# Decoder layer with latent self-attention, cross-attention and a mixture of experts

A Trainium2 kernel in raw Bass, and a series of changes to it. Each change is traced through the code, then its result is given.

The kernel runs one decoder layer on 512 tokens in two sequences of 256: rotary self-attention over a latent, cross-attention to a context of 512 keys per sequence, then a shared expert and eight routed experts. Each engine has its own unrolled instruction stream, and named semaphores alone order the streams. In cross-attention, 16 units each form a query in PSUM bank 5 or 6; ScalarE writes its rounded part to one of five slots of `QA`, and VectorE writes the remainder to `QB`. TensorE multiplies both with `KA` and `KB`, first for the row maxima in banks 0 and 1, and two trips later for the exponentials in banks 2 and 3. GpSimd clears the maxima rows of `QB`, sums the probabilities of every unit but the last and issues the expert weight loads.

## The inputs

The reference program's inputs, by name, type and shape:

~~~text
x: float32 [2, 256, 256]
ctx_512: float32 [2, 512, 64]
L0_attn_Wq_down: float32 [64, 256]
L0_attn_bq_down: float32 [64]
L0_attn_Wkv_down: float32 [64, 256]
L0_attn_bkv_down: float32 [64]
L0_attn_Wq_up: float32 [128, 64]
L0_attn_bq_up: float32 [128]
L0_attn_Wk_up: float32 [128, 64]
L0_attn_bk_up: float32 [128]
L0_attn_Wv_up: float32 [256, 64]
L0_attn_bv_up: float32 [256]
L0_attn_Wo: float32 [256, 256]
L0_attn_bo: float32 [256]
L0_xattn_Wq: float32 [2048, 256]
L0_xattn_w_kc_q: float32 [16, 128, 192]
L0_xattn_w_kc_kv: float32 [16, 128, 64]
L0_xattn_W_qr: float32 [16, 192, 64]
L0_xattn_W_kr: float32 [16, 64, 64]
L0_xattn_Wo: float32 [256, 2048]
L0_ffn_gate: float32 [8, 256]
L0_ffn_expert_bias: float32 [8]
L0_ffn_w1: float32 [8, 128, 256]
L0_ffn_w2: float32 [8, 256, 128]
L0_ffn_w3: float32 [8, 128, 256]
L0_ffn_shared_w1: float32 [128, 256]
L0_ffn_shared_w2: float32 [256, 128]
L0_ffn_shared_w3: float32 [128, 256]
~~~

## The kernel

This version passes the check below. Parts that the changes do not touch are left out, as marked.

~~~python
from contextlib import ExitStack
import concourse.bass as bass
from concourse import mybir
F32 = mybir.dt.float32
F32R = mybir.dt.float32r
BF16 = mybir.dt.bfloat16
ACT = mybir.ActivationFunctionType
ALU = mybir.AluOpType
AX = mybir.AxisListType
P = 128
D = 256
T = 512
NT = T // P
SEQ = 256
NH = 16
HD = 16
NQUAD = NH // 4
NPAIR = NH // 2
LK = 512
DC = 64
NKC = LK // P
NE = 8
EPS = 1e-5
KROWS = 3 * HD
NUNIT = 2 * NPAIR
NGRP = 2 * NQUAD
ALAG = 2
PK = 776
LATE_STACKS = [(0, 3), (1, 0), (1, 1), (1, 2)]
def product_slots():
    slots = {}
    for p in range(NPAIR):
        fast = p < 4
        i, j = (p // 2, 2 * (p % 2)) if fast else (p - 2, 1)
        for step, q, at in [("E", p + 2, j), ("M", p, j if fast else j + 1), ("G", p + 1, j + 1 if fast else j + 2)]:
            if q < NPAIR:
                slots.setdefault((i, at), []).append((step, q))
    return slots
PRODUCTS = product_slots()
SH = 792
LAG = 2
NQ = 2 * LAG + 1
JOBS = ([(0, -1)] + [(0, e) for e in range(4)] + [(1, -1)] + [(0, e) for e in range(4, NE)]
        + [(1, e) for e in range(NE)])
LAST0 = 9
def decoder_layer(nc, xT_in, pk_in, rope_in, spread_in, wE_in, wcT_in, wq_in, bv_up, xn_in, bo, wop_in, wu_in, sh_in,
                  kv_in, w13_in, w2_in, out):
    stack = ExitStack()
    with stack:
        def sb(name, shape, dt=F32, scope=stack):
            return scope.enter_context(nc.sbuf_tensor(name, shape, dt))
        def sem(name):
            return stack.enter_context(nc.semaphore(name))
        cx = ExitStack()
        lat = sb("lat", [P, T], scope=cx)
        rtmp = sb("rtmp", [P, 2, 2, T], scope=cx)
        pk = sb("pk", [P, PK], scope=cx)
        spread_f = sb("spread_f", [P, 4 * P], scope=cx)
        busy = sb("busy", [P, 2 * P], BF16, scope=cx)
        cx.close()
        probs = sb("probs", [P, 2, NKC, 512])
        ident = sb("ident", [P, P])
        ones64 = sb("ones64", [P, DC])
        eps_col = sb("eps_col", [P, 1])
# ... lines 65 to 71 left out
        U_sb = sb("U_sb", [P, NPAIR, D])
        kv_dup = sb("kv_dup", [P, 2 * NKC, 2, DC])
        KA = sb("KA", [P, 2 * LK], F32R)
        KB = sb("KB", [DC + 4, 2 * LK], F32R)
# ... lines 76 to 99 left out
        CT = sb("CT", [P, NQUAD, T], scope=early)
        CN = sb("CN", [P, NQUAD, T], scope=early)
# ... lines 102 to 113 left out
        QS = sb("QS", [P, NPAIR, T], F32R, scope=early)
        KS = sb("KS", [P, NPAIR, T], F32R, scope=early)
# ... lines 116 to 146 left out
        QA = sb("QA", [P, NQ, 2, SEQ], F32R, scope=late)
        QB = sb("QB", [DC + 4, NQ, 2, SEQ], F32R, scope=late)
# ... lines 149 to 154 left out
        ps = stack.enter_context(nc.psum_tensor("ps", [P, 8, 512], F32))
# ... lines 156 to 213 left out
        kvT_sb = sem("kvT_sb")
        kvT_lo = sem("kvT_lo")
        xbo = sem("xbo")
        proj_ps = [sem(f"proj_ps{k}") for k in range(2)]
        r_sb = [sem(f"r_sb{k}") for k in range(3)]
        st_sb = [sem(f"st_sb{k}") for k in range(3)]
        mv_sb = [sem(f"mv_sb{k}") for k in range(3)]
        ve_sb = [sem(f"ve_sb{k}") for k in range(3)]
        rstd_sb = [sem(f"rstd_sb{k}") for k in range(3)]
        norm_sb = [sem(f"norm_sb{k}") for k in range(3)]
        nT_ps = [sem(f"nT_ps{k}") for k in range(2)]
        nT_sb = [sem(f"nT_sb{k}") for k in range(2)]
        q_ps = sem("q_ps")
        qhi_sb = sem("qhi_sb")
        qlo_sb = sem("qlo_sb")
        qzero = sem("qzero")
        xmax_ps = sem("xmax_ps")
        xmax_sb = sem("xmax_sb")
        xmhi_sb = sem("xmhi_sb")
        xmsplit_sb = sem("xmsplit_sb")
        xmT_ps = sem("xmT_ps")
        xm_sb = sem("xm_sb")
        xexp_ps = sem("xexp_ps")
        xexp_sb = sem("xexp_sb")
        xadd_sb = sem("xadd_sb")
        xlast_sb = sem("xlast_sb")
        xsum_done = sem("xsum_done")
        xpv_done = sem("xpv_done")
        xrcp_sb = sem("xrcp_sb")
        ctxn_sb = sem("ctxn_sb")
        const2 = sem("const2")
# ... lines 245 to 261 left out
        def _(sp):
# ... lines 263 to 266 left out
            def product_weights(g):
                pairs, hs = slice(2 * g, 2 * g + 2), slice(4 * g, 4 * g + 4)
                sp.dma_start(wE[:, pairs, :], wE_in[:, pairs, :]).then_inc(ld_wg[g], 16)
                sp.dma_start(wcT[:, hs], wcT_in[:, hs]).then_inc(ld_wg[g], 16)
                sp.dma_start(wq[:, hs, :], wq_in[:, hs, :]).then_inc(ld_wg[g], 16)
# ... lines 272 to 290 left out
        def _(pool):
            g = nc.gpsimd
            pool.dma_start(kvp[:], kv_in).then_inc(ld_kv, 16)
            g.memset(ident[:], 0.0).then_inc(consts, 1)
            pool.wait_ge(consts, 1)
            g.affine_select(out=ident[:], in_=ident[:], pattern=[[-1, P]], compare_op=ALU.not_equal, fill=1.0,
# ... lines 297 to 323 left out
            for b in range(2):
                bs = slice(NKC * b, NKC * b + NKC)
                H = DC // 2
                g.tensor_tensor(kv_tmp[:, bs, 0:H], kv_raw[:, bs, H:DC], kvs_sb[:, :, 0:H], ALU.mult).then_inc(kv_rot, 1)
# ... lines 328 to 341 left out
                g.tensor_tensor(x_nat[:, t, :], x_nat[:, t, :], bo_row[:], ALU.add).then_inc(xbo, 1)
            def reciprocal_root(k, t):
                pool.wait_ge(mv_sb[k], t + 1)
                g.tensor_tensor(rstd[:, k, t, 0:1], mv[:, k, t, 1:2], eps_col[:], ALU.add).then_inc(ve_sb[k], 1)
                pool.wait_ge(ve_sb[k], t + 1)
                g.tensor_tensor(rstd[:, k, t, 1:2], rstd[:, k, t, 0:1], mhalf[:], ALU.pow).then_inc(rstd_sb[k], 1)
            pool.wait_ge(consts, 7)
            for t in range(2):
                reciprocal_root(0, t)
            pool.wait_ge(M_out, NPAIR)
            pool.wait_ge(U_out, NPAIR // 2)
            def blank_maxima(n):
                pool.wait_ge(q_ps, n + 1)
                g.memset(QB[DC:DC + 4, n % NQ, :, :].bitcast(F32), 0.0).then_inc(qzero, 1)
                pool.wait_ge(qzero, n + 1)
            blank_maxima(0)
            blank_maxima(1)
            g.memset(pick_f[:], 0.0).then_inc(pick_set, 1)
            for part in range(2):
                pool.wait_ge(pick_set, part + 1)
                g.affine_select(out=pick_f[:], in_=pick_f[:], pattern=[[-1, NE]], compare_op=ALU.not_equal, fill=1.0,
                                base=-NE * part, channel_multiplier=1).then_inc(pick_set, 1)
            pool.wait_ge(pick_set, 3)
            g.tensor_copy(pick[:], pick_f[:].unsqueeze(2).broadcast_to([P, NE, P])).then_inc(pick_set, 1)
            g.memset(gate_rows[:].bitcast(F32), 0.0).then_inc(pick_set, 1)
            pool.wait_ge(exp_sb, 4 * NGRP)
            pool.dma_start(w13T[:], w13_in).then_inc(ld_moe, 16)
            pool.dma_start(w2T[:], w2_in).then_inc(ld_moe, 16)
            g.memset(before[:], 1.0).then_inc(const2, 1)
            pool.wait_ge(const2, 1)
            g.affine_select(out=before[:], in_=before[:], pattern=[[1, NE], [-1, NE]], compare_op=ALU.is_gt, fill=0.0,
                            base=0, channel_multiplier=0).then_inc(const2, 1)
            for n in range(NUNIT + LAG - 1):
                m = n - LAG
                if m >= 0:
                    s = m % 2
                    pool.wait_ge(xexp_sb, NKC * m + 2)
                    if m >= 2:
                        pool.wait_ge(xsum_done, m - 1)
                    g.tensor_tensor(psums[:, s, :], probs[:, s, 0, :], probs[:, s, 1, :], ALU.add).then_inc(xadd_sb, 1)
                    for kc in range(2, NKC):
                        pool.wait_ge(xexp_sb, NKC * m + kc + 1)
                        pool.wait_ge(xadd_sb, 3 * m + kc - 1)
                        g.tensor_tensor(psums[:, s, :], psums[:, s, :], probs[:, s, kc, :], ALU.add).then_inc(xadd_sb, 1)
                if n + 2 < NUNIT:
                    if m >= 0:
                        pool.wait_ge(xadd_sb, 3 * m + 3)
                    else:
                        pool.wait_ge(const2, 2)
                    blank_maxima(n + 2)
                if n in (3, 4):
                    reciprocal_root(0, n - 1)
                if n == NPAIR + LAG + 3:
                    reciprocal_root(1, 0)
                if n == NPAIR + LAG + 4:
                    reciprocal_root(1, 1)
            reciprocal_root(1, 2)
            reciprocal_root(1, 3)
            def scaled(k):
                pool.wait_ge(gates_sb, k // 2 + 1)
                e = 4 * (k // 2) + 2 + k % 2
                g.tensor_tensor(xe[:, 1, e], x2T[:, :, SEQ:2 * SEQ], gates[:, k, :].unsqueeze(1).broadcast_to([P, 2, SEQ]),
                                ALU.mult).then_inc(xe_pool, 1)
            scaled(0)
            scaled(1)
            scaled(2)
# ... lines 408 to 410 left out
        def up_bank(q):
            return 4 + q % 3
        def gates_bank(b, v):
            return (7, 6)[v % 2] if b == 0 else (7, 1)[v % 2]
        def xe_ready(b, e):
            if b == 0:
                return xe_dve, e + 1
            k = 2 * (e // 4) + e % 2 + 1
            return (xe_pool, k) if e // 2 % 2 else (xe_dve, NE + k)
        def query_bank(n):
            return 5 if n == 1 else 6
        @block.tensor
        def _(pe):
            def bank(k):
                return ps[:, k, :]
            def keep_busy(count, k):
                for _ in range(count):
                    pe.matmul(ps[:, k, 0:2 * P], busy[:, 0:P], busy[:], start=True, stop=True)
            pe.wait_ge(busy_set, 1)
            keep_busy(20, 0)
            pe.wait_ge(ld_x, 16)
            pe.wait_ge(ld_pk, 16)
            for c in range(2):
                mm = pe.matmul(bank(4), WdT[:, c, :], xT[:, c, :], start=(c == 0), stop=(c == 1))
            mm.then_inc(lat_ps, 1)
            keep_busy(6, 0)
            pe.wait_ge(lat_sb, 1)
            for swap in range(2):
                for kq in range(2):
                    rows = slice(DC * kq, DC * kq + DC)
                    pe.matmul(bank(4 + 2 * kq + swap), WuT[rows, swap, :], lat[rows, :], start=True, stop=True).then_inc(up_ps, 1)
            def values(t0):
                if t0 == 0:
                    pe.wait_ge(half_sb, 1)
                else:
                    pe.wait_ge(v_sb, 1)
                for k in range(2):
                    t = t0 + k
                    mm = pe.matmul(ps[:, 4, k * D:k * D + D], lat[0:DC, t * P:(t + 1) * P], WvT, start=True, stop=True)
                mm.then_inc(v_ps, 1)
            def stack_tiles(n, qs, first_bank):
                half, kq = n // 2, n % 2
                pe.wait_ge(hi_sb, n + 1)
                pe.wait_ge(lo_sb, n + 1)
                for part, src in enumerate([dhi, dlo]):
                    for k, q in enumerate(qs):
                        rows = slice(32 * q, 32 * q + 32)
                        mm = pe.matmul(bank(first_bank + k), spread[rows, kq, part, :], src[rows, kq, half, :], start=(part == 0),
                                       stop=(part == 1), tile_position=(32 * q, 0))
                mm.then_inc(stack_ps, 1)
# ... lines 461 to 493 left out
            def attn_maxT(i):
                if i == 0:
                    pe.wait_ge(consts, 2)
                pe.wait_ge(mpad_sb, i + 1)
                pe.wait_ge(M_out, 2 if i == 0 else min(NPAIR, i + 3))
                for pr in range(2):
                    for u in range(2):
                        mm = pe.transpose(ps[:, 7, pr * SEQ + u * P:pr * SEQ + (u + 1) * P], mpad[:, i % 2, u, pr, :], ident[:])
                mm.then_inc(mT_ps, 1)
            def attn_exp(i, pr):
                b, g = i // NQUAD, i % NQUAD
                n = 2 * i + pr
                if pr == 0:
                    pe.wait_ge(mT_sb, i + 1)
                if n >= 1:
                    pe.wait_ge(exp_sb, 2 * n)
                for kc in range(2):
                    for par in range(2):
                        r = slice(64 * par, 64 * par + KROWS + 2)
                        mm = pe.matmul(ps[:, 2 + par, kc * SEQ:(kc + 1) * SEQ],
                                       KS[r, 2 * g + pr, b * SEQ + kc * P:b * SEQ + (kc + 1) * P],
                                       QS[r, 2 * g + pr, b * SEQ:(b + 1) * SEQ], start=True, stop=True)
                mm.then_inc(exp_ps, 1)
# ... lines 517 to 530 left out
            def attn_sum(i):
                b, g = i // NQUAD, i % NQUAD
                if i == 0:
                    pe.wait_ge(consts, 7)
                pe.wait_ge(ct_sb, i + 1)
                pe.matmul(ps[:, 4, SEQ:2 * SEQ], sel[:], CT[:, g, b * SEQ:(b + 1) * SEQ], start=True, stop=True).then_inc(sum_ps, 1)
            def attn_proj(t, o, gs):
                pe.wait_ge(cn_sb, NQUAD * (t // 2 + 1))
                if t == 0:
                    pe.wait_ge(ld_wop, 16)
                for g in gs:
                    mm = pe.matmul(o, CN[:, g, t * P:(t + 1) * P], WoPT[:, g, :], start=(g == 0), stop=(g == NQUAD - 1))
                if NQUAD - 1 in gs:
                    mm.then_inc(proj_ps[0], 1)
            def normed_T(k, src, t, bank_no):
                pe.wait_ge(norm_sb[k], t + 1)
                for c in range(2):
                    mm = pe.transpose(ps[:, bank_no, c * P:(c + 1) * P], src[:, t, c * P:(c + 1) * P], ident[:])
                mm.then_inc(nT_ps[k], 1)
# ... lines 550 to 596 left out
            def step_U(v, o):
                pe.wait_ge(ld_wu[v], 16)
                for p in range(2):
                    for k in range(2):
                        h = 4 * v + 2 * p + k
                        mm = pe.matmul(o[DC * k:DC * k + DC, p * D:(p + 1) * D], wu[:, h, D:D + DC], wu[:, h, 0:D],
                                       start=True, stop=True)
                mm.then_inc(U_ps, 1)
# ... lines 605 to 655 left out
            def query(n):
# ... lines 657 to 662 left out
                    pe.wait_ge(nT_sb[0], 4)
                if n >= 2:
                    pe.wait_ge(qlo_sb, 2 * n)
                if n >= 3:
                    pe.wait_ge(xm_sb, 2 * (n - 2))
                for c in range(2):
                    mm = pe.matmul(ps[:, query_bank(n), 0:SEQ], M_sb[:, c, p, :], x1T[:, c, b * SEQ:(b + 1) * SEQ], start=(c == 0), stop=(c == 1))
                mm.then_inc(q_ps, 1)
            def xmax(n, r):
                b = n // NPAIR
                hh, qt = r // 2, r % 2
                u = 4 * n + r
                s = n % NQ
                if r == 0:
                    pe.wait_ge(qzero, n + 1)
                    pe.wait_ge(qhi_sb, 4 * n + 4)
                    pe.wait_ge(qlo_sb, 2 * n + 2)
                if u >= 2:
                    pe.wait_ge(xmax_sb, u - 1)
                q = slice(qt * P, qt * P + P)
                o = bank(u % 2)
                pe.matmul(o, QA[:, s, hh, q], KA[:, b * LK:(b + 1) * LK], start=True, stop=False)
                pe.matmul(o, QB[:, s, hh, q], KB[:, b * LK:(b + 1) * LK],
                          start=False, stop=True).then_inc(xmax_ps, 1)
            def xmaxT(n):
                pe.wait_ge(xmsplit_sb, n + 1)
                pe.wait_ge(qlo_sb, 2 * min(NUNIT, n + 3))
                if n >= 1:
                    pe.wait_ge(xm_sb, 2 * n)
                for qt in range(2):
                    mm = pe.transpose(ps[0:4, 6, qt * P:(qt + 1) * P],
                                      xmsplit[:, n % 4, qt, :, :].rearrange("p h s -> p (h s)"), ident[:])
                mm.then_inc(xmT_ps, 1)
            def xexp(n, kc):
                b = n // NPAIR
                u = NKC * n + kc
                s = n % NQ
                if kc == 0:
                    pe.wait_ge(xm_sb, 2 * n + 2)
                if u == 0:
                    pe.wait_ge(exp_sb, 4 * NGRP)
                if u >= 2:
                    pe.wait_ge(xexp_sb, u - 1)
                k0 = b * LK + kc * P
                o = bank(2 + u % 2)
                pe.matmul(o, KA[:, k0:k0 + P], QA[:, s, :, :], start=True, stop=False)
                pe.matmul(o, KB[:, k0:k0 + P], QB[:, s, :, :], start=False, stop=True).then_inc(xexp_ps, 1)
            def xsum(n):
                if n == NUNIT - 1:
                    pe.wait_ge(xlast_sb, NKC - 1)
                else:
                    pe.wait_ge(xadd_sb, 3 * n + 3)
                for hh in range(2):
                    mm = pe.matmul(ps[DC * hh:DC * hh + DC, 4 + n % 2, SEQ:2 * SEQ], ones64[:],
                                   psums[:, n % 2, hh * SEQ:(hh + 1) * SEQ], start=True, stop=True)
                mm.then_inc(xsum_done, 1)
            def xpv(n, kc):
                b = n // NPAIR
                pe.wait_ge(xexp_sb, NKC * n + kc + 1)
                if kc == 0 and n < 2:
                    pe.wait_ge(sums_sb, NGRP)
# ... lines 724 to 730 left out
            def out_proj(t, p):
                o = ps[:, 7, 0:SEQ] if t < 2 else ps[:, t - 2, 0:SEQ]
                pe.wait_ge(ctxn_sb, NPAIR * (t // 2) + p + 1)
                if t == 1 and p == 0:
                    pe.wait_ge(r_sb[1], 1)
                if t >= 2 and p == 0:
                    pe.wait_ge(xmax_sb, 4 * NUNIT)
                    pe.matmul(o, ident[:], x1[:, t, :], start=True, stop=False)
                mm = pe.matmul(o, ctxn[:, p, t * P:(t + 1) * P], U_sb[:, p, :], start=(p == 0 and t < 2), stop=(p == NPAIR - 1))
                if p == NPAIR - 1:
                    mm.then_inc(proj_ps[1], 1)
# ... lines 742 to 750 left out
            def gates_T(b, o):
                pe.wait_ge(route[b], 9)
                for u in range(2):
                    mm = pe.transpose(o[0:2 * NE, u * P:(u + 1) * P], ghl[:, 2 * b + u, :].bitcast(F32), ident[:])
                mm.then_inc(rows_ps, 1)
            def spread_gates(b, v):
                pe.wait_ge(rows_sb, b + 1)
                if b == 0 and v == 0:
                    pe.wait_ge(pick_set, 5)
                if b == 0 and v == 1:
                    pe.wait_ge(xm_sb, 2 * NUNIT)
                if b == 1 and v == 0:
                    pe.wait_ge(xe_dve, NE)
                if b == 1 and v == 1:
                    pe.wait_ge(nT_sb[1], NT)
                if b == 0 and v >= 2:
                    pe.wait_ge(xe_dve, 2 * v - 2)
                if b == 1 and v == 2:
                    pe.wait_ge(xe_dve, NE + 2)
                if b == 1 and v == 3:
                    pe.wait_ge(gates_sb, 1)
                for k in range(2):
                    mm = pe.matmul(ps[:, gates_bank(b, v), k * SEQ:(k + 1) * SEQ], pick[:, 2 * v + k, :], gate_rows[:, b, :],
                                   start=True, stop=True)
                mm.then_inc(gates_ps, 1)
            def base_rows(b, u):
                pe.matmul(ps[:, 2 + b, u * D:(u + 1) * D], ident[:], x2[:, 2 * b + u, :], start=(u == 0), stop=False,
                          skip_group_check=True)
            def up(q):
                b, e = JOBS[q]
                if q < 2:
                    pe.wait_ge(ctxn_sb, NUNIT - 1 + q)
# ... lines 783 to 788 left out
                if e >= 0:
                    sem_, count = xe_ready(b, e)
                    pe.wait_ge(sem_, count)
                for w in range(2):
                    for c in range(2):
                        if e < 0:
                            lhsT, rhs = sw13T[:, w, c, :], x2T[:, c, b * SEQ:(b + 1) * SEQ]
                        else:
                            lhsT, rhs = w13T[:, e, w, c, :], xe[:, b, e, c, :]
                        mm = pe.matmul(ps[:, up_bank(q), w * SEQ:(w + 1) * SEQ], lhsT, rhs, start=(c == 0), stop=(c == 1))
                mm.then_inc(up_done, 1)
            def down(q):
                b, e = JOBS[q]
                pe.wait_ge(hid_sb, q + 1)
                for u in range(2):
                    o = ps[:, 2 + b, u * D:(u + 1) * D]
                    if e < 0:
                        mm = pe.matmul(o, hsh[:, b, u * P:(u + 1) * P], sw2T, start=False, stop=False,
                                       skip_group_check=True)
                    else:
                        mm = pe.matmul(o, hid[:, q % 3, u * P:(u + 1) * P], w2T[:, e, :], start=False,
                                       stop=(e == NE - 1), skip_group_check=True)
                mm.then_inc(down_done, 1)
            query(0)
            query(1)
            for n in range(NUNIT + LAG):
                for r in range(4):
                    if n == 0 and r % 2 == 0:
                        attn_exp(NGRP - 1, r // 2)
                    if n < 3 and r == 0:
                        attn_sum(NGRP - 3 + n)
                    if n < NUNIT:
                        xmax(n, r)
                    if LAG <= n < NUNIT + LAG:
                        xexp(n - LAG, r)
                    if n < 2 and r == 2:
                        attn_pv(NGRP - 2 + n)
                    if n in (3, 4) and r < 2:
                        if n == 3 and r == 0:
                            pe.wait_ge(mT_sb, NGRP)
                        if n == 4 and r == 0:
                            pe.wait_ge(r_sb[0], 3)
                        attn_proj(n - 1, ps[:, 7, 0:D], (2 * r, 2 * r + 1))
                    if n == 5 and r in (1, 3):
                        if r == 1:
                            pe.wait_ge(r_sb[0], NT)
                        else:
                            pe.wait_ge(nT_sb[0], 3)
                        normed_T(0, x1, 2 + r // 2, 7)
# ... lines 838 to 850 left out
                    if n == NUNIT:
                        out_proj(2, r)
                        out_proj(3, r)
                    if n == NUNIT and r == 2:
                        gates_T(0, ps[:, 7, 0:SEQ])
                    if n == NUNIT and r == 3:
                        spread_gates(0, 0)
                    if n == NUNIT + 1 and r == 1:
                        out_proj(2, 4)
                        out_proj(3, 4)
                        spread_gates(0, 1)
                    if n == NUNIT + 1 and r == 3:
                        out_proj(2, 5)
                        out_proj(3, 5)
                        spread_gates(0, 2)
                    if r == 1 and 1 <= n <= NUNIT:
                        xmaxT(n - 1)
                    if r == 3 and n + 2 < NUNIT:
                        query(n + 2)
                if n >= LAG + 1:
                    for kc in range(NKC):
                        xpv(n - LAG - 1, kc)
                    xsum(n - LAG - 1)
            spread_gates(0, 3)
            for kc in range(NKC):
                xpv(NUNIT - 1, kc)
            xsum(NUNIT - 1)
            out_proj(2, 6)
            out_proj(3, 6)
            up(0)
            pe.wait_ge(xexp_sb, NKC * NUNIT)
            base_rows(0, 0)
            out_proj(2, 7)
# ... lines 884 to 905 left out
            down(5)
            for q in range(8, len(JOBS)):
                up(q)
                down(q - 2)
# ... lines 910 to 915 left out
        def _(act):
# ... lines 917 to 923 left out
            def half_out(kq):
                act.wait_ge(lo_sb, kq + 1)
                a.activation(dense[:, kq, 0, :], ps[:, 4 + 2 * kq, :], ACT.Identity,
                             bias=bias_u[:, 2 * kq:2 * kq + 1]).then_inc(half_sb, 1)
            def stack_out(kq, count, pairs, first_bank):
                act.wait_ge(stack_ps, count)
                src = ps[:, first_bank:first_bank + 2, :]
                if kq == 0:
                    a.activation(KS[:, pairs, :], src, ACT.Identity, bias=one_rows).then_inc(stack_act, 1)
                else:
                    a.activation(QS[:, pairs, :], src, ACT.Copy).then_inc(stack_act, 1)
            def rotated_hi(kq):
                act.wait_ge(rot_sb, kq + 1)
                a.activation(dhi[:, kq, 1, :], dense[:, kq, 1, :], ACT.Copy).then_inc(hi_sb, 1)
            half_out(0)
            stack_out(0, 1, slice(0, 2), 0)
            half_out(1)
            stack_out(1, 2, slice(0, 2), 0)
            def attn_exp(i, pr):
                n = 2 * i + pr
                act.wait_ge(exp_ps, n + 1)
                if pr == 0 and i >= 2:
                    act.wait_ge(pv_done, i - 1)
                for par in range(2):
                    a.activation(probs[:, i % 2, 2 * pr + par, :], ps[:, 2 + par, :], ACT.Exp, scale=0.25).then_inc(exp_sb, 1)
            def attn_sums_out(i):
                act.wait_ge(sum_ps, i + 1)
                if i >= 1:
                    act.wait_ge(rcp_sb, i)
                a.activation(sums[:], ps[:, 4, SEQ:2 * SEQ], ACT.Copy).then_inc(sums_sb, 1)
            def step_E(p):
                act.wait_ge(E_ps, p + 1)
                if p >= 2:
                    act.wait_ge(G_ps, p - 1)
                a.activation(E_sb[:, p % 2].rearrange("p a b -> p (a b)"), ps[0:96, 5, 0:2 * P], ACT.Copy).then_inc(E_out, 1)
            def step_G(p):
                act.wait_ge(G_ps, p + 1)
                if p >= 2:
                    act.wait_ge(M_ps, p - 1)
                a.activation(G_sb[:, p % 2, :], ps[:, 6, 0:P], ACT.Copy).then_inc(G_out, 1)
            def step_M(p):
                act.wait_ge(M_ps, p + 1)
                a.activation(M_sb[:, :, p, :], ps[:, 7, 0:D].rearrange("p (c m) -> p c m", c=2), ACT.Copy).then_inc(M_out, 1)
            def step_U(v, o):
                act.wait_ge(U_ps, v + 1)
                a.activation(U_sb[:, 2 * v:2 * v + 2, :].rearrange("p a b -> p (a b)"), o, ACT.Copy).then_inc(U_out, 1)
            def context_T(b):
                ks = slice(b * LK, (b + 1) * LK)
                act.wait_ge(kvT_ps, b + 1)
                a.activation(KA[:, ks], ps[:, 4, :], ACT.Copy).then_inc(kvT_sb, 1)
                if b == 0:
                    act.wait_ge(ones_ready, 1)
                act.wait_ge(kvT_sb, 2 * b + 1)
                a.activation(KB[0:DC, ks], KA[0:DC, ks].bitcast(F32), ACT.Copy).then_inc(kvT_sb, 1)
            def attn_ct(i):
                b, g = i // NQUAD, i % NQUAD
                act.wait_ge(pv_done, i + 1)
                a.activation(CT[:, g, b * SEQ:(b + 1) * SEQ], ps[:, 4, 0:SEQ], ACT.Copy).then_inc(ct_sb, 1)
            def normed_T(k, dst, t, bank_no):
                act.wait_ge(nT_ps[k], t + 1)
                a.activation(dst[:, :, t * P:(t + 1) * P], ps[:, bank_no, 0:D].rearrange("p (c q) -> p c q", c=2),
                             ACT.Copy).then_inc(nT_sb[k], 1)
            step_E(0)
            step_E(1)
            step_G(0)
            for i in range(NGRP + 1):
                for j in range(4):
                    if i == 0 and j in (1, 2):
                        rotated_hi(j - 1)
                    if (i, j) == LATE_STACKS[0]:
                        stack_out(0, 3, slice(4, 6), 2)
                    if (i, j) == LATE_STACKS[2]:
                        stack_out(1, 5, slice(4, 6), 2)
                    if i >= ALAG and j % 2 == 0:
                        attn_exp(i - ALAG, j // 2)
# ... lines 999 to 1004 left out
                    for step, p in PRODUCTS.get((i, j), []):
                        if step == "E":
                            step_E(p)
                        elif step == "M":
                            step_M(p)
                        else:
                            step_G(p)
                    if i == 6 and j == 1:
                        step_U(0, ps[:, 5, :])
                    if i == 7 and j == 1:
                        step_U(1, ps[:, 5, :])
                    if i == 8 and j < 2:
                        step_U(2 + j, ps[:, j, :])
                    if i == 8 and j >= 2:
                        normed_T(0, x1T, j - 2, 8 - j)
            def query_hi(n):
                act.wait_ge(q_ps, n + 1)
                for rows in range(2):
                    for hh in range(2):
                        h = slice(DC * hh, DC * hh + DC)
                        o = h if rows == 0 else slice(DC * (1 - hh), DC * (1 - hh) + DC)
                        a.activation(QA[o, n % NQ, hh, :], ps[h, query_bank(n), 0:SEQ], ACT.Copy).then_inc(qhi_sb, 1)
            def xexp(n, kc):
                u = NKC * n + kc
                act.wait_ge(xexp_ps, u + 1)
                if kc == 0 and n >= 2:
                    act.wait_ge(xpv_done, n - 1)
                    act.wait_ge(xadd_sb, 3 * n - 3)
                a.activation(probs[:, n % 2, kc, :], ps[:, 2 + u % 2, :], ACT.Exp).then_inc(xexp_sb, 1)
            def gate_exp(b, o):
                act.wait_ge(gate_ps, b + 1)
                a.activation(gexp[:, 2 * b:2 * b + 2].rearrange("p a b -> p (a b)"), o[:, 0:2 * NE], ACT.Tanh,
                             scale=0.5).then_inc(gexp_sb, 1)
            def gates_T(b, o):
                act.wait_ge(rows_ps, b + 1)
                if b == 0:
                    act.wait_ge(pick_set, 5)
                a.activation(gate_rows[0:2 * NE, b, :], o[0:2 * NE, 0:SEQ], ACT.Copy).then_inc(rows_sb, 1)
            def gates_out(v):
                act.wait_ge(gates_ps, 6 if v == 1 else 7)
                a.activation(gates[:, v - 1:v + 1, :].rearrange("p k q -> p (k q)"), ps[:, gates_bank(1, v), :],
                             ACT.Copy).then_inc(gates_sb, 1)
            def silu(q):
                act.wait_ge(up_done, q + 1)
                if q >= 3:
                    act.wait_ge(hid_sb, q - 2)
                a.activation(sil[:, q % 3, :], ps[:, up_bank(q), 0:SEQ], ACT.Silu).then_inc(sil_sb, 1)
            def maxima_rows(n):
                act.wait_ge(xmT_ps, n + 1)
                for hh in range(2):
                    a.activation(QB[DC:DC + 4, n % NQ, hh, :], ps[0:4, 6, 0:SEQ], ACT.Copy,
                                 scale=own_rows[0:4, hh:hh + 1]).then_inc(xm_sb, 1)
            act.wait_ge(mask_set, 3)
            query_hi(0)
# ... lines 1059 to 1099 left out
        def _(dve):
# ... lines 1101 to 1104 left out
            def half_lo(kq):
                dve.wait_ge(hi_sb, kq + 1)
                v.scalar_tensor_tensor(out=dlo[:, kq, 0, :], in0=ps[:, 4 + 2 * kq, :], scalar=bias_u[:, 2 * kq:2 * kq + 1],
                                       in1=dhi[:, kq, 0, :].bitcast(F32), op0=ALU.add, op1=ALU.subtract).then_inc(lo_sb, 1)
            def sine(kq):
                if kq == 0:
                    dve.wait_ge(ld_rope, 16)
                dve.wait_ge(up_ps, 2 + kq + 1)
                v.scalar_tensor_tensor(out=rtmp[:, kq, 0, :].rearrange("p (b t) -> p b t", b=2),
                                       in0=ps[:, 5 + 2 * kq, :].rearrange("p (b t) -> p b t", b=2),
                                       scalar=bias_u[:, 2 * kq + 1:2 * kq + 2],
                                       in1=rope[:, 1:2, :].broadcast_to([P, 2, SEQ]), op0=ALU.add, op1=ALU.mult).then_inc(rot_sin, 1)
            def rotated_lo(kq):
                dve.wait_ge(hi_sb, 2 + kq + 1)
                v.tensor_tensor(dlo[:, kq, 1, :], dense[:, kq, 1, :], dhi[:, kq, 1, :].bitcast(F32),
                                ALU.subtract).then_inc(lo_sb, 1)
            def stack_out(kq, count, pairs):
                dve.wait_ge(stack_ps, count)
                if kq == 0:
                    v.tensor_scalar(KS[:, pairs, :], ps[:, 2:4, :], one_rows, None, ALU.add).then_inc(stack_dve, 1)
                else:
                    v.tensor_copy(QS[:, pairs, :], ps[:, 2:4, :]).then_inc(stack_dve, 1)
# ... lines 1127 to 1141 left out
            def context_lo(b):
                ks = slice(b * LK, (b + 1) * LK)
                dve.wait_ge(kvT_sb, 2 * b + 1)
                v.tensor_tensor(KA[DC:P, ks], ps[DC:P, 4, :], KA[DC:P, ks].bitcast(F32), ALU.subtract).then_inc(kvT_lo, 1)
# ... lines 1146 to 1154 left out
            def norm_stats(k, t, src, base):
                if k < 2:
                    dve.wait_ge(proj_ps[k], t + 1)
                else:
                    dve.wait_ge(down_done, LAST0 + 1 if t < 2 else len(JOBS))
                if base is not None:
                    v.tensor_tensor(resid[:, t, :], src, base[:, t, :], ALU.add).then_inc(r_sb[k], 1)
# ... lines 1162 to 1166 left out
            def norm_apply(k, t, dst, src=None):
                dve.wait_ge(rstd_sb[k], t + 1)
                v.tensor_scalar(dst[:, t, :], resid[:, t, :] if src is None else src, mv[:, k, t, 0:1], rstd[:, k, t, 1:2], ALU.subtract,
                                ALU.mult).then_inc(norm_sb[k], 1)
            def attn_max(i, pr):
                dve.wait_ge(max_ps, 2 * i + pr + 1)
                if pr == 0 and i >= 2:
                    dve.wait_ge(mpad_sb, i - 1)
                v.tensor_reduce(mneg[:, i % 2, :, 2 * pr:2 * pr + 2].rearrange("p u h -> p h u"),
                                ps[:, 0:2, :].rearrange("p h (u k) -> p h u k", u=2), AX.X, ALU.max,
                                negate=True).then_inc(max_sb, 1)
            def max_split(i):
                dve.wait_ge(max_sb, 2 * i + 2)
# ... lines 1180 to 1188 left out
            def max_rows(i):
                b, g = i // NQUAD, i % NQUAD
                dve.wait_ge(mT_ps, i + 1)
                q = QS[:, 2 * g:2 * g + 2, b * SEQ:(b + 1) * SEQ]
                v.tensor_tensor(q, ps[:, 7, :].rearrange("p (s q) -> p s q", s=2), q.bitcast(F32), ALU.add).then_inc(mT_sb, 1)
            for i in range(NGRP + 1):
                for j in range(4):
# ... lines 1196 to 1203 left out
                    if (i, j) == LATE_STACKS[1]:
                        stack_out(0, 4, slice(6, 8))
                    if (i, j) == LATE_STACKS[3]:
                        stack_out(1, 6, slice(6, 8))
                    if i < NGRP and j == 2:
                        max_split(i)
                    if i >= ALAG + 2 and j == 0:
                        attn_norm(i - ALAG - 2)
                    if i in (2, 3) and j == 1:
                        context_lo(i - 2)
                    if i == NGRP - 1 and j >= 2:
                        if j == 2:
                            dve.wait_ge(xbo, NT)
                        norm_stats(0, j - 2, ps[:, 8 - j, 0:D], x_nat)
                    if i == NGRP and j >= 2:
                        norm_apply(0, j - 2, x1)
            def query_lo(n):
                for hh in range(2):
                    dve.wait_ge(qhi_sb, 4 * n + 4)
                    h = slice(DC * hh, DC * hh + DC)
                    v.tensor_tensor(QB[0:DC, n % NQ, hh, :], ps[h, query_bank(n), 0:SEQ], QA[h, n % NQ, hh, :].bitcast(F32),
                                    ALU.subtract).then_inc(qlo_sb, 1)
            def xmax(n, r):
                u = 4 * n + r
                hh, qt = r // 2, r % 2
                dve.wait_ge(xmax_ps, u + 1)
                v.tensor_reduce(xmneg[:, n % 4, qt, hh:hh + 1], ps[:, u % 2, :], AX.X, ALU.max,
                                negate=True).then_inc(xmax_sb, 1)
            def xmax_split(n):
                dve.wait_ge(xmax_sb, 4 * n + 4)
                if n >= 4:
                    dve.wait_ge(xmT_ps, n - 3)
                v.tensor_copy(xmhi[:, n % 4], xmneg[:, n % 4]).then_inc(xmhi_sb, 1)
                dve.wait_ge(xmhi_sb, n + 1)
                v.tensor_copy(xmsplit[:, n % 4, :, :, 0], xmhi[:, n % 4].bitcast(F32))
                v.tensor_tensor(xmsplit[:, n % 4, :, :, 1], xmneg[:, n % 4], xmhi[:, n % 4].bitcast(F32),
                                ALU.subtract).then_inc(xmsplit_sb, 1)
            def xrecip(n):
                dve.wait_ge(xsum_done, n + 1)
                dve.wait_ge(xpv_done, n + 1)
                if n >= 2:
                    dve.wait_ge(ctxn_sb, n - 1)
                v.reciprocal(xrcp[:, n % 2, :], ps[:, 4 + n % 2, SEQ:2 * SEQ]).then_inc(xrcp_sb, 1)
            def xnorm(n):
                b, p = n // NPAIR, n % NPAIR
                dve.wait_ge(xrcp_sb, n + 1)
                v.tensor_tensor(ctxn[:, p, b * SEQ:(b + 1) * SEQ], ps[:, 4 + n % 2, 0:SEQ], xrcp[:, n % 2, :],
                                ALU.mult).then_inc(ctxn_sb, 1)
            def routing(b):
                ts = slice(2 * b, 2 * b + 2)
                dve.wait_ge(gexp_sb, b + 1)
                if b == 0:
# ... lines 1256 to 1277 left out
            def scaled(b, e):
                k = e % 2
                dve.wait_ge(gates_ps, (1, 2, 3, 4, 5, 6, 8)[4 * b + e // 2])
                v.tensor_tensor(xe[:, b, e], x2T[:, :, b * SEQ:(b + 1) * SEQ],
                                ps[:, gates_bank(b, e // 2), k * SEQ:(k + 1) * SEQ].unsqueeze(1).broadcast_to([P, 2, SEQ]),
                                ALU.mult).then_inc(xe_dve, 1)
            query_lo(0)
            query_lo(1)
            for n in range(NUNIT + LAG + 2):
# ... lines 1287 to 1318 left out
                if n == NUNIT + 1:
                    for kc in range(1, NKC):
                        dve.wait_ge(xexp_sb, NKC * (NUNIT - 1) + kc + 1)
                        if kc == 1:
                            dve.wait_ge(xsum_done, NUNIT - 2)
# ... lines 1324 to 1328 left out
            def hidden(q):
                dve.wait_ge(sil_sb, q + 1)
                b, e = JOBS[q]
                dst = hsh[:, b, :] if e < 0 else hid[:, q % 3, :]
                if q >= 3:
                    dve.wait_ge(down_done, q - 2)
                v.tensor_tensor(dst, sil[:, q % 3, :], ps[:, up_bank(q), SEQ:2 * SEQ], ALU.mult).then_inc(hid_sb, 1)
# ... lines 1336 to 1369 left out
def rotary_tables():
# ... lines 1371 to 1375 left out
    rope_c = np.tile(cos.T, (4, 1))
    rope_s = np.concatenate([np.tile(-sin.T, (2, 1)), np.tile(sin.T, (2, 1))], 0)
# ... lines 1378 to 1436 left out
def kernel(**inputs):
# ... lines 1438 to 1442 left out
    for name, a in laid_out(inputs).items():
        a = np.ascontiguousarray(a)
        arrays[f"in_{name}"] = a
        args.append(nc.dram_tensor(f"in_{name}", a.shape, mybir.dt.from_np(a.dtype), kind="ExternalInput").ap())
    args.append(nc.dram_tensor("out_0", (2, SEQ, D), F32, kind="ExternalOutput").ap())
# ... lines 1448 to 1451 left out
~~~

## The check

Each version is built for the chip and then run in the instruction-level simulator with its race detector on. The run must end, and the outputs must be finite and agree with the reference within bounds. A version can fail by a data race (a PSUM bank conflict among them), a semaphore race, a deadlock, NaN or inf, wrong values, a read of memory that it has not written, or a refusal by the build. The simulator fills memory that was never written with NaN and refuses most reads of bytes that still belong to an earlier tile.

## Change 1, to the kernel above

~~~diff
--- before.py
+++ after.py
@@ -1219,7 +1219,7 @@
                         norm_apply(0, j - 2, x1)
             def query_lo(n):
                 for hh in range(2):
-                    dve.wait_ge(qhi_sb, 4 * n + 4)
+                    dve.wait_ge(qhi_sb, 2 * n + 2)
                     h = slice(DC * hh, DC * hh + DC)
                     v.tensor_tensor(QB[0:DC, n % NQ, hh, :], ps[h, query_bank(n), 0:SEQ], QA[h, n % NQ, hh, :].bitcast(F32),
                                     ALU.subtract).then_inc(qlo_sb, 1)
~~~

The change lowers the count of `qhi_sb` for which `query_lo` waits from `4 * n + 4` to `2 * n + 2`. Two things are to be checked: whether ScalarE and VectorE never read bank `query_bank(n)` at the same time, and whether `qhi_sb` at `2 * n + 2` stands, for every `n`, for finished writes of the `QA[h, n % NQ, hh, :]` that `query_lo(n)` reads.

`query_bank(0)` is 6. `query_hi(0)` issues four activations, each reading `ps[h, query_bank(n), 0:SEQ]` and adding 1 to `qhi_sb`: two with `rows` 0, for `hh` 0 and 1, then two with `rows` 1 that read the same two halves again. At `n` 0 the new line lets VectorE go at 2, when only the `rows` 0 pair is counted. `query_lo(0)` with `hh` 0 then reads partitions 0-63 of bank 6 while the third activation, `rows` 1 and `hh` 0, reads partitions 0-63 of bank 6. No wait stands between the two. The Trainium skill's page on PSUM forbids two engines in one bank and quadrant at once, two reads included.

`qhi_sb` still rises by 4 per `n`. The count 2 does stand for both `QA[h, 0, hh, :]`, but at `n` 1 the wait is for 4, which `query_hi(0)` alone supplies, so slot 1 may be unwritten. That second fault lies in `query_lo(1)`, which VectorE issues after `query_lo(0)`, so the conflict in bank 6 is met first.

Verdict: it fails with a data race.

Result: the version failed with a data race.

~~~text
PsumBankConflict: PSUM bank conflict (core 0): DVE READ(ps) and the earlier Activation READ(ps) both use PSUM bank 6, partitions 0-31, and nothing orders them: the earlier instruction is Activation instruction #87 and engine DVE is only synchronized with Activation instructions through #86. Two engines may not access one 2048-byte PSUM bank within the same 32-partition quadrant at the same time, reads included and whether or not their bytes overlap (here partitions 0-63 on Activation and 0-63 on DVE): the bank is one single-ported RAM per partition and the hardware does not arbitrate. On trn2 the NEFF runs to completion and NRT reports TRAINIUM_NC_ERROR_TYPE_PSUM_COLLISION (NRT_EXEC_COMPLETED_WITH_ERR, code 1004), a colliding read can return corrupted data and a colliding Activation or DVE write is mostly dropped; measured for every pairing of a PE write, an Activation read or write and a DVE read or write in one block, clean across quadrants and across banks. Order the two with a semaphore wait, or put them on different banks. (neuron-cc's scheduler fences such pairs, in a pass concourse does not run; Tile serializes the accesses to each PSUM bank.)
[cut]
~~~

## Change 2, to the kernel above

~~~diff
--- before.py
+++ after.py
@@ -226,6 +226,7 @@
         q_ps = sem("q_ps")
         qhi_sb = sem("qhi_sb")
         qlo_sb = sem("qlo_sb")
+        qdup_sb = sem("qdup_sb")
         qzero = sem("qzero")
         xmax_ps = sem("xmax_ps")
         xmax_sb = sem("xmax_sb")
@@ -354,8 +355,16 @@
                 pool.wait_ge(q_ps, n + 1)
                 g.memset(QB[DC:DC + 4, n % NQ, :, :].bitcast(F32), 0.0).then_inc(qzero, 1)
                 pool.wait_ge(qzero, n + 1)
+            def other_half(n):
+                for hh in range(2):
+                    h, o = slice(DC * hh, DC * hh + DC), slice(DC * (1 - hh), DC * (1 - hh) + DC)
+                    pool.wait_ge(qhi_sb, 2 * n + hh + 1)
+                    g.tensor_copy(QA[o, n % NQ, hh, :], QA[h, n % NQ, hh, :].bitcast(F32)).then_inc(qdup_sb, 1)
+                    pool.wait_ge(qdup_sb, 2 * n + hh + 1)
             blank_maxima(0)
+            other_half(0)
             blank_maxima(1)
+            other_half(1)
             g.memset(pick_f[:], 0.0).then_inc(pick_set, 1)
             for part in range(2):
                 pool.wait_ge(pick_set, part + 1)
@@ -389,6 +398,7 @@
                     else:
                         pool.wait_ge(const2, 2)
                     blank_maxima(n + 2)
+                    other_half(n + 2)
                 if n in (3, 4):
                     reciprocal_root(0, n - 1)
                 if n == NPAIR + LAG + 3:
@@ -426,6 +436,10 @@
             def keep_busy(count, k):
                 for _ in range(count):
                     pe.matmul(ps[:, k, 0:2 * P], busy[:, 0:P], busy[:], start=True, stop=True)
+            def keep_warm(count):
+                ones = ident[:].bitcast(BF16)
+                for _ in range(count):
+                    pe.matmul(ps[:, 7, 0:2 * P], ones[:, 0:P], ones, start=True, stop=True)
             pe.wait_ge(busy_set, 1)
             keep_busy(20, 0)
             pe.wait_ge(ld_x, 16)
@@ -675,7 +689,7 @@
                 s = n % NQ
                 if r == 0:
                     pe.wait_ge(qzero, n + 1)
-                    pe.wait_ge(qhi_sb, 4 * n + 4)
+                    pe.wait_ge(qdup_sb, 2 * n + 2)
                     pe.wait_ge(qlo_sb, 2 * n + 2)
                 if u >= 2:
                     pe.wait_ge(xmax_sb, u - 1)
@@ -817,6 +831,8 @@
                         attn_exp(NGRP - 1, r // 2)
                     if n < 3 and r == 0:
                         attn_sum(NGRP - 3 + n)
+                    if n == 0 and r in (0, 2):
+                        keep_warm(6)
                     if n < NUNIT:
                         xmax(n, r)
                     if LAG <= n < NUNIT + LAG:
@@ -863,6 +879,8 @@
                         out_proj(2, 5)
                         out_proj(3, 5)
                         spread_gates(0, 2)
+                    if n == 1 and r == 1:
+                        keep_warm(6)
                     if r == 1 and 1 <= n <= NUNIT:
                         xmaxT(n - 1)
                     if r == 3 and n + 2 < NUNIT:
@@ -1019,11 +1037,11 @@
                         normed_T(0, x1T, j - 2, 8 - j)
             def query_hi(n):
                 act.wait_ge(q_ps, n + 1)
-                for rows in range(2):
-                    for hh in range(2):
-                        h = slice(DC * hh, DC * hh + DC)
-                        o = h if rows == 0 else slice(DC * (1 - hh), DC * (1 - hh) + DC)
-                        a.activation(QA[o, n % NQ, hh, :], ps[h, query_bank(n), 0:SEQ], ACT.Copy).then_inc(qhi_sb, 1)
+                if n >= NQ:
+                    act.wait_ge(xexp_ps, NKC * (n - NQ) + NKC)
+                for hh in range(2):
+                    h = slice(DC * hh, DC * hh + DC)
+                    a.activation(QA[h, n % NQ, hh, :], ps[h, query_bank(n), 0:SEQ], ACT.Copy).then_inc(qhi_sb, 1)
             def xexp(n, kc):
                 u = NKC * n + kc
                 act.wait_ge(xexp_ps, u + 1)
@@ -1219,7 +1237,7 @@
                         norm_apply(0, j - 2, x1)
             def query_lo(n):
                 for hh in range(2):
-                    dve.wait_ge(qhi_sb, 4 * n + 4)
+                    dve.wait_ge(qhi_sb, 2 * n + 2)
                     h = slice(DC * hh, DC * hh + DC)
                     v.tensor_tensor(QB[0:DC, n % NQ, hh, :], ps[h, query_bank(n), 0:SEQ], QA[h, n % NQ, hh, :].bitcast(F32),
                                     ALU.subtract).then_inc(qlo_sb, 1)
~~~

The change moves the cross-half copies of `QA` from `query_hi` to a GpSimd function `other_half`, counted by `qdup_sb`, and adds `keep_warm` matmuls into PSUM bank 7. Two things are to be checked: whether bank 7 holds nothing still to be read at each `keep_warm` call, and whether every access of a `QA` slot is ordered by the new `qhi_sb`, `qdup_sb` and `xexp_ps` waits without a cycle.

The last readers of bank 7 before the calls are `max_rows`, counted by `mT_sb`, and ScalarE's `step_M`, counted by `M_out`. `attn_maxT(7)` waits for `M_out` at 8 and `attn_exp(NGRP - 1, 0)` for `mT_sb` at 8, both ahead of the first `keep_warm`. `attn_proj` at `n` 3 then overwrites columns 0-255, all that `keep_warm` touches, with `start=(g == 0)`.

`qhi_sb` rises by 2 per `n`, so `2 * n + 2` means ScalarE has left the bank. Each copy waits for its source at `2 * n + hh + 1`, and `qdup_sb` at `2 * n + 2` gives `xmax(n, 0)` all four pieces. On reuse, `xexp_ps` at `NKC * (n - NQ) + NKC` covers `xexp(n - 5)`, which TensorE issued behind `xmax(n - 5)` and its waits.

`xexp(n - 5)` belongs to trip `n - 3` and `query(n)` to trip `n - 2`, so that wait closes no circle. GpSimd's adds before `other_half(n + 2)` reach `3n - 3`. TensorE's `xsum(n - 2)`, the last one ahead of `xmax(n + 2)`, asks for just that count. ScalarE's first wait for more is in `xexp(n + 1, 0)`, whose matmuls follow `xmax(n + 2)`, which already required `query_hi(n + 2)`.

Verdict: it passes the check.

Result: the version passed the check.

## Change 3, on top of change 2

~~~diff
--- before.py
+++ after.py
@@ -360,7 +360,6 @@
                     h, o = slice(DC * hh, DC * hh + DC), slice(DC * (1 - hh), DC * (1 - hh) + DC)
                     pool.wait_ge(qhi_sb, 2 * n + hh + 1)
                     g.tensor_copy(QA[o, n % NQ, hh, :], QA[h, n % NQ, hh, :].bitcast(F32)).then_inc(qdup_sb, 1)
-                    pool.wait_ge(qdup_sb, 2 * n + hh + 1)
             blank_maxima(0)
             other_half(0)
             blank_maxima(1)
~~~

The change removes the GpSimd wait on `qdup_sb` that followed each copy in `other_half`. Two things are to be checked: whether `qdup_sb` at `2 * n + 2` still tells `xmax(n)` that both copies into `QA` have landed, and whether no later GpSimd instruction relied on the removed wait for bytes that another core reads or writes.

Each copy adds 1 to `qdup_sb` when it completes, two per `n`. The Trainium skill's GPSIMD page says an instruction completes only when all eight cores are done, and each core takes its instructions in order. So `qdup_sb` at `2 * n + 2` still tells `xmax(n)` that both copies of `n` have landed.

`other_half(0)` is followed by `blank_maxima(1)`, whose memset is itself awaited through `qzero`, so the copies of `n` 0 are finished there. After `other_half(1)` the next instruction is `g.memset(pick_f[:], 0.0)`, with no wait in front. The copy with `n` 1 and `hh` 0 reads `QA` on partitions 0-63 and writes 64-127; core 0 takes its first 16 rows and writes partitions 64-79. The `hh` 1 copy waits only for `qhi_sb` at 4, which ScalarE raises.

The same page says consecutive Pool instructions are no barrier between cores. The memset covers 128 partitions, and core 4 writes partitions 64-79 of it. Core 4 can start that share while core 0 is still writing the same partitions for the copy: two unordered writers in one 16-partition block.

Verdict: it fails with a data race.

Result: the version failed with a data race.

~~~text
RaceCondition: Serialization hazard (Pool instruction with Q7 core 0 writing SBUF partitions 64-79 then Pool instruction with Q7 core 4 writing SBUF partitions 64-79): the earlier instruction is Pool instruction #47 and engine Pool is only synchronized with Pool instructions through #46 when the current instruction issues; two Q7 cores both reading, or both writing, the same 16 SBUF partitions at the same time can corrupt data and hang the Pool engine (seen on trn2 hardware). Make the Pool engine wait for the earlier instruction's completion before it issues the current one.
Earlier instruction:
I-168 :  PL TensorCopy wait:S[qhi_sb]>=3 out=[dt.float32r@QA_set+164352:[[2560, 64], [1, 256]]] in=[dt.float32@QA_set+512:[[2560, 64], [1, 256]]]  update:S[qdup_sb]++1
Current instruction:
[cut]
~~~

## Change 4, on top of change 2

This one passes the check and is taken as given; later changes start from it.

~~~diff
--- before.py
+++ after.py
@@ -1037,8 +1037,6 @@
                         normed_T(0, x1T, j - 2, 8 - j)
             def query_hi(n):
                 act.wait_ge(q_ps, n + 1)
-                if n >= NQ:
-                    act.wait_ge(xexp_ps, NKC * (n - NQ) + NKC)
                 for hh in range(2):
                     h = slice(DC * hh, DC * hh + DC)
                     a.activation(QA[h, n % NQ, hh, :], ps[h, query_bank(n), 0:SEQ], ACT.Copy).then_inc(qhi_sb, 1)
~~~

## Change 5, on top of change 4

~~~diff
--- before.py
+++ after.py
@@ -689,7 +689,7 @@
                 s = n % NQ
                 if r == 0:
                     pe.wait_ge(qzero, n + 1)
-                    pe.wait_ge(qdup_sb, 2 * n + 2)
+                    pe.wait_ge(qhi_sb, 4 * n + 4)
                     pe.wait_ge(qlo_sb, 2 * n + 2)
                 if u >= 2:
                     pe.wait_ge(xmax_sb, u - 1)
~~~

The change makes `xmax` wait, at `r == 0`, for `qhi_sb` at `4 * n + 4` in place of `qdup_sb` at `2 * n + 2`. Two things are to be checked: whether the halves of `QA` that `other_half(n)` writes are complete when `xmax(n, 0)` reads them, and whether `qhi_sb` can reach `4 * n + 4` without any `query` issued behind that wait.

`xmax(0, 0)` multiplies `QA[:, s, hh, q]` over all 128 partitions. For `hh` 0, ScalarE writes partitions 0-63 and GpSimd's `other_half(0)` writes 64-127 and adds to `qdup_sb`. The three waits are now `qzero` at 1, `qhi_sb` at 4 and `qlo_sb` at 2. `qzero` 1 comes from `blank_maxima(0)`, which GpSimd runs before `other_half(0)`. `qhi_sb` counts only activations, two per `n`, so 4 means `query_hi(0)` and `query_hi(1)`. `qlo_sb` 2 comes from `query_lo(0)`, which waits only for `qhi_sb`. None of them follows a GpSimd copy, so the matmul can read partitions 64-127 of slot 0 before they are written.

At `n` 1 the count asked is 8, which needs `query_hi(3)` and so `query(3)`. TensorE issues `query(3)` at `r == 3` of trip 1, behind `xmax(1, 0)` at `r == 0`. Only queries 0, 1 and 2 are out by then, and `qhi_sb` stops at 6. That second fault is a deadlock, but `xmax(0, 0)` is issued a trip earlier, so the unordered read is met first.

Verdict: it fails with a data race.

Result: the version failed with a data race.

~~~text
RaceCondition: Single-core race (core 0)
READ(QA) without proper synchronization with prior op WRITE(QA) which is Pool instruction #44, but this READ is only synchronized with Pool instructions through #43.
Prior Instruction I-161 :  PL TensorCopy wait:S[qhi_sb]>=1 out=[dt.float32r@QA_set+163840:[[2560, 64], [1, 256]]] in=[dt.float32@QA_set:[[2560, 64], [1, 256]]]  update:S[qdup_sb]++1
Current Instruction I-1129 :  PE Matmult wait:S[qlo_sb]>=2 out=[dt.float32@ps_set:[[4096, 128], [1, 512]]] in=[dt.float32r@KA_set:[[1024, 128], [1, 512]], dt.float32r@QA_set:[[2560, 128], [1, 128]]] start_tensor_calc=True stop_tensor_calc=False tile_size=(128, 128) tile_position=(0, 0) 
~~~
